# A change to a kernel

A Trainium2 kernel in raw Bass. Each change is traced through the code before it is run; then its result is given, and at the end why.

## The inputs

The reference program's inputs, by name, type and shape:

~~~text
r_dense_t: float32 [512, 256]
ids: int32 [512, 26]
tbl_0: float32 [1250, 64]
tbl_1: float32 [1000, 64]
tbl_2: float32 [12500, 64]
tbl_3: float32 [1000, 64]
tbl_4: float32 [1250, 64]
tbl_5: float32 [125000, 64]
tbl_6: float32 [1000, 64]
tbl_7: float32 [1000, 64]
tbl_8: float32 [1250, 64]
tbl_9: float32 [1250, 64]
tbl_10: float32 [125000, 64]
tbl_11: float32 [1250, 64]
tbl_12: float32 [1250, 64]
tbl_13: float32 [125000, 64]
tbl_14: float32 [12500, 64]
tbl_15: float32 [12500, 64]
tbl_16: float32 [1000, 64]
tbl_17: float32 [12500, 64]
tbl_18: float32 [1000, 64]
tbl_19: float32 [1000, 64]
tbl_20: float32 [12500, 64]
tbl_21: float32 [1000, 64]
tbl_22: float32 [12500, 64]
tbl_23: float32 [12500, 64]
tbl_24: float32 [1250, 64]
tbl_25: float32 [1250, 64]
W_top1: float32 [768, 512]
b_top1: float32 [512]
W_top2: float32 [512, 256]
b_top2: float32 [256]
W_top3: float32 [256, 1]
L0_rec_Wd: float32 [128, 256]
L0_rec_gd: float32 [128]
L0_rec_bd: float32 [128]
L0_rec_Ws: float32 [128, 64]
L0_rec_gs: float32 [128]
L0_rec_bs: float32 [128]
L0_rec_Wsi: float32 [32, 26]
L0_rec_gsi: float32 [32]
L0_rec_bsi: float32 [32]
L0_rec_Wl: float32 [512, 528]
L0_rec_gl: float32 [512]
L0_rec_bl: float32 [512]
~~~

## The kernel

This version passes the check below. Parts that the changes do not touch are left out, as marked.

~~~python
from contextlib import ExitStack
import numpy as np
import concourse.bass as bass
from concourse import mybir
ALU = mybir.AluOpType
ACT = mybir.ActivationFunctionType
AX = mybir.AxisListType
F32 = mybir.dt.float32
BF16 = mybir.dt.bfloat16
I32 = mybir.dt.int32
P = 128
EPS = 1e-5
B = 512
NT = 26
D = 64
E = 128
PR = 32
NI = PR + 1
DD = 256
MD = 512
USED = 384
H1, H2 = 512, 256
TILES = B // P
CH = NT * P // P
PAIRS = CH // 2
PERIOD = CH // 2
SPC = 6
SPB = 512 // PR
BANKS = P // SPB
J, G = 4, P // 4
IW = PR + 2
NZ = IW - 1
QA, QB = 4, 9
SUM_SLOT = divmod(1, QB)
DENSE_SUM_SLOT = divmod(NZ, QB)
CONST_SLOT = divmod(NZ + 1, QB)
GZ = 8
ZSTEPS = G // GZ
PARTS = 3
LAG_TURN, LAG_EMBED, LAG_PROJECT, LAG_SUM_BANK, LAG_NORM_BANK, LAG_Z, LAG_COPY_Z = 0, 1, 3, 4, 5, 6, 7
LAG_REGROUP_0 = (8, 9)
LAG_INTERACT, LAG_NORM_OUT, LAG_TURN_OUT = (8, 9), 9, 10
LAG_LAYER_1, LAG_LAYER_2 = (11, 12), 13
DENSE_AT = (2, 4, 6)
FOLD_AT = 4
FOLD_STEPS = -(-9 // 2)
DK, HK, ZK = DD // P, H1 // P, USED // P
CONSTS = {"ws": 2 * E, "gs": E, "wsi_t": PR, "wsi_rows": PERIOD * PR, "row_sample": PERIOD * SPC, "part_masks": 2 * PARTS, "bs": E, "eye": P, "gd": 1, "bd": 1,
          "gsi_p": 1, "gsi_q": QB, "bsi_col": P, "gl": ZK, "bl": ZK, "b1": HK, "b2": H2 // P, "w3": H2 // P}
VOCAB = [1250, 1000, 12500, 1000, 1250, 125000, 1000, 1000, 1250, 1250, 125000, 1250, 1250,
         125000, 12500, 12500, 1000, 12500, 1000, 1000, 12500, 1000, 12500, 12500, 1250, 1250]
def chunk_samples(c):
    return P * c // NT, (P * c + P - 1) // NT
def bank_pieces(k):
    half, kb = divmod(k, BANKS // 2)
    pieces = []
    for c in range(PERIOD):
        s0, s1 = chunk_samples(c)
        a, b = max(s0, SPB * kb), min(s1, SPB * kb + SPB - 1)
        if a <= b:
            pieces.append((half * PERIOD + c, a - s0, a - SPB * kb, b - a + 1))
    return pieces
def bank_after(u):
    return [k for k in range(BANKS) if bank_pieces(k)[-1][0] // 2 == u]
def z_after(u):
    return [k // 2 for k in bank_after(u) if k % 2]
def lagged(i, t, lag, own, before):
    if t >= lag:
        return [(i, t - lag)] if own else []
    return [(i - 1, t - lag + PAIRS)] if before else []
def behind(tile, n, depth):
    return not (isinstance(tile, int) and n < depth)
def build(nc, rows_at, tables, consts, dense, wl_slots, bsi_fold, w1, w2, y_out):
    with ExitStack() as ctx:
        def sb(name, shape, dt=F32):
            return ctx.enter_context(nc.sbuf_tensor(name, shape, dt))
        def psum(name, shape):
            return ctx.enter_context(nc.psum_tensor(name, shape, F32))
        def sem(name):
            return ctx.enter_context(nc.semaphore(name))
        consts_sb = sb("consts_sb", [P, sum(CONSTS.values())])
        def const(name, rows=P):
            names = list(CONSTS)
            at = sum(CONSTS[k] for k in names[:names.index(name)])
            return consts_sb[0:rows, at:at + CONSTS[name]]
# ... lines 86 to 89 left out
        row_sample = const("row_sample")
        wsit_raw, masks_sb = const("wsi_t", NT), const("part_masks", PARTS * PARTS)
# ... lines 92 to 99 left out
        ws_c = sb("ws_c", [P, 2, E])
        wsi_mean = sb("wsi_mean", [P, PERIOD])
        wsi_rows = sb("wsi_rows", [P, PERIOD, PR])
        wsi_c = sb("wsi_c", [P, PERIOD * SPC, PR])
        wsit_mean = sb("wsit_mean", [NT, 1])
        wsit_c = sb("wsit_c", [NT, PR])
# ... lines 106 to 128 left out
        x_t = sb("x_t", [P, TILES, G, J])
        emb = sb("emb", [P, CH, D])
        emb_t = sb("emb_t", [P, PAIRS, P])
        sq_junk = sb("sq_junk", [P, 2, E])
        y_var = sb("y_var", [P, CH])
        y_std = sb("y_std", [P, CH])
        y_rstd = sb("y_rstd", [P, CH])
        y_norm = sb("y_norm", [P, CH, E])
        proj_sq = sb("proj_sq", [P, 2, SPB * PR])
        p_var = sb("p_var", [P, BANKS, SPB])
# ... lines 139 to 145 left out
        o_std = sb("o_std", [P, 1])
        o_rstd = sb("o_rstd", [P, 1])
        o_hat = sb("o_hat", [P, USED])
        z_t = sb("z_t", [P, ZK, P])
        h1_t = sb("h1_t", [P, HK, P])
        h2_t = sb("h2_t", [P, H2 // P, P])
        y_sb = sb("y_sb", [1, TILES, G, J])
        ps_t = [psum(f"ps_t{r}", [P, P]) for r in range(2)]
        ps_y = [psum(f"ps_y{r}", [P, 2, E]) for r in range(2)]
        ps_p = [psum(f"ps_p{r}", [P, SPB * PR]) for r in range(2)]
        ps_z = psum("ps_z", [P, 512])
        ps_m = psum("ps_m", [P, 512])
        def y_bank(u):
            return ps_m[:, 0:2 * E].rearrange("p (r e) -> p r e", r=2) if u == PAIRS - 1 else ps_y[u % 2][:]
        rows_loaded = sem("rows_loaded")
        consts_loaded = sem("consts_loaded")
        x_loaded = sem("x_loaded")
        wl_loaded = sem("wl_loaded")
        top_loaded = sem("top_loaded")
        index_ready = sem("index_ready")
        dve_prep = sem("dve_prep")
        wsi_placed = sem("wsi_placed")
        eps_ready = sem("eps_ready")
        weights_ready = sem("weights_ready")
        sc_summed = sem("sc_summed")
        x_projected = sem("x_projected")
# ... lines 172 to 177 left out
        x_ready = sem("x_ready")
        gathered = [sem(f"gathered{c}") for c in range(CH)]
        pair_turned = sem("pair_turned")
        pair_copied = sem("pair_copied")
# ... lines 182 to 184 left out
        y_rstd_ready = sem("y_rstd_ready")
        y_normed = sem("y_normed")
        bank_projected = sem("bank_projected")
        bank_squared = sem("bank_squared")
        p_var_ready = sem("p_var_ready")
        p_std_ready = sem("p_std_ready")
        p_rstd_ready = sem("p_rstd_ready")
        p_hat_ready = sem("p_hat_ready")
        dense_summed = sem("dense_summed")
        sums_folded = sem("sums_folded")
        const_folded = sem("const_folded")
        z_ready = sem("z_ready")
        z_copied = sem("z_copied")
        z_moved = sem("z_moved")
        sums_taken = sem("sums_taken")
        x_summed = sem("x_summed")
        z_regrouped_act = sem("z_regrouped_act")
        z_regrouped_dve = sem("z_regrouped_dve")
        m_free = sem("m_free")
        o_ready = sem("o_ready")
        o_stats_ready = sem("o_stats_ready")
        o_mv_ready = sem("o_mv_ready")
        o_std_ready = sem("o_std_ready")
        o_rstd_ready = sem("o_rstd_ready")
        o_hat_ready = sem("o_hat_ready")
        o_turned = sem("o_turned")
# ... lines 211 to 217 left out
        DS_ROWS = slice(PR * DENSE_SUM_SLOT[0], PR * DENSE_SUM_SLOT[0] + PR)
        PLAIN_SLOTS = [qb for qb in range(QB) if qb not in (SUM_SLOT[1], DENSE_SUM_SLOT[1], CONST_SLOT[1])]
        REGROUP = ((slice(0, G - GZ), ZSTEPS - 1), (slice(G - GZ, G), ZSTEPS))
        ACT_JS, DVE_JS = (0, 1), (2, 3)
        REGROUPED_ACT = len(REGROUP) * QA * len(ACT_JS)
        REGROUPED_DVE = len(REGROUP) * QA * len(DVE_JS)
        WL_PIECE = 3
        HALVES = ((0, 7), (7, PAIRS))
# ... lines 226 to 245 left out
        def _(pool):
            halves = pool.alloc_register("halves")
            pool.reg_mov(halves, 1)
            def gather():
                for c in range(CH):
                    for half, (lo, hi) in enumerate(HALVES):
                        if c == 2 * lo:
                            pool.wait_ge(index_ready, halves)
                            pool.reg_add(halves, halves, 1)
                    pool.indirect_dma_start(
                        out=emb[:, c, :], out_offset=None, in_=tables,
                        in_offset=bass.IndirectOffsetOnAxis(
                            ap=tile_index[:, c:c + 1], axis=0),
                    ).then_inc(gathered[c], 16)
# ... lines 260 to 262 left out
        def _(act):
            def std_dense():
                act.wait_ge(x_stats_ready, TILES)
                nc.scalar.activation(x_std[:].rearrange("p (t a) -> p t a", a=1), x_mv[:, :, 1:2], ACT.Sqrt,
                                     bias=eps_sb[:, 0:1]).then_inc(x_std_ready, 1)
            def scale_dense():
                act.wait_ge(x_turned, 1)
                for t in range(TILES):
                    nc.scalar.activation(x_t[:, t].rearrange("p g j -> p j g"),
                                         ps_z[:, t * P:(t + 1) * P].rearrange("p (j g) -> p j g", j=J),
                                         ACT.Identity, bias=bd_sb[:, 0:1], scale=gd_sb[:, 0:1]
                                         ).then_inc(x_ready, 1)
            def copy_pair(i, t):
                n = PAIRS * i + t
                act.wait_ge(pair_turned, n + 1)
                if behind(i, t, 4):
                    act.wait_ge(pair_embedded, n - 3)
                nc.scalar.copy(emb_t[:, t, :], ps_t[t % 2][:]).then_inc(pair_copied, 1)
            def square_pair(i, t):
                n = PAIRS * i + t
                act.wait_ge(pair_embedded, n + 1)
                for r in range(2):
                    nc.scalar.activation(sq_junk[:, r, :], y_bank(t)[:, r, :], ACT.Square,
                                         scale=float(E) ** -0.5,
                                         accum_out=y_var[:, 2 * t + r:2 * t + r + 1]
                                         ).then_inc(y_squared, 1)
                act.wait_ge(y_squared, 2 * n + 2)
                if behind(i, t, 4):
                    act.wait_ge(y_rstd_ready, n - 3)
                nc.scalar.activation(y_std[:, 2 * t:2 * t + 2], y_var[:, 2 * t:2 * t + 2], ACT.Sqrt,
                                     bias=eps_sb[:, 0:1]).then_inc(y_std_ready, 1)
            def square_bank(i, k):
                m = BANKS * i + k
                act.wait_ge(bank_projected, m + 1)
                if behind(i, k, 2):
                    act.wait_ge(p_var_ready, m - 1)
                nc.scalar.activation(proj_sq[:, k % 2, :], ps_p[k % 2][:], ACT.Square,
                                     scale=float(PR) ** -0.5).then_inc(bank_squared, 1)
            def std_bank(i, k):
                m = BANKS * i + k
                act.wait_ge(p_var_ready, m + 1)
                if behind(i, k, 4):
                    act.wait_ge(p_rstd_ready, m - 3)
                nc.scalar.activation(p_std[:, k, :], p_var[:, k, :], ACT.Sqrt,
                                     bias=eps_sb[:, 0:1]).then_inc(p_std_ready, 1)
            def regroup_z(i, part, j):
                groups, steps = REGROUP[part]
                act.wait_ge(z_copied, ZSTEPS * i + steps)
                if part == 0 and behind(i, 0, 1):
                    act.wait_ge(o_ready, i)
                for qa in range(QA):
                    nc.scalar.copy(z_qp[PR * qa:PR * qa + PR, j, groups, :],
                                   z_jp[PR * j:PR * j + PR, qa, groups, :]
                                   ).then_inc(z_regrouped_act, 1)
            def std_out(i):
                act.wait_ge(o_mv_ready, i + 1)
                nc.scalar.activation(o_std[:], o_mv[:, 1:2], ACT.Sqrt,
                                     bias=eps_sb[:, 0:1]).then_inc(o_std_ready, 1)
            def scale_z(i):
                act.wait_ge(o_turned, i + 1)
                for c in range(ZK):
                    nc.scalar.activation(z_t[:, c, :], ps_m[:, c * P:(c + 1) * P], ACT.Identity,
                                         bias=bl_sb[:, c:c + 1], scale=gl_sb[:, c:c + 1]
                                         ).then_inc(z_t_ready, 1)
            def relu_1(i, part):
                n = HK // len(LAG_LAYER_1)
                act.wait_ge(h1_summed, len(LAG_LAYER_1) * i + part + 1)
                for c in range(n * part, n * part + n):
                    nc.scalar.activation(h1_t[:, c, :], ps_m[:, c * P:(c + 1) * P], ACT.Relu,
                                         bias=b1_sb[:, c:c + 1]).then_inc(h1_ready, 1)
            def relu_2(i):
                act.wait_ge(h2_summed, i + 1)
                for c in range(H2 // P):
                    nc.scalar.activation(h2_t[:, c, :], ps_m[:, c * P:(c + 1) * P], ACT.Relu,
                                         bias=b2_sb[:, c:c + 1]).then_inc(h2_ready, 1)
            def copy_y(i):
                act.wait_ge(y_summed, i + 1)
                nc.scalar.copy(y_sb[0:1, bass.ds(i, 1)].rearrange("p a g j -> p a j g"),
                               ps_m[0:1, 0:P].rearrange("p (a j g) -> p a j g", a=1, j=J)
                               ).then_inc(m_free, 1)
            def step(i, t, own, before):
                for tile, u in lagged(i, t, LAG_NORM_BANK, own, before):
                    for k in bank_after(u):
                        std_bank(tile, k)
                for tile, u in lagged(i, t, LAG_TURN, own, before):
                    copy_pair(tile, u)
                for tile, u in lagged(i, t, LAG_SUM_BANK, own, before):
                    for k in bank_after(u):
                        square_bank(tile, k)
                for tile, u in lagged(i, t, LAG_EMBED, own, before):
                    square_pair(tile, u)
                for n, lag in enumerate(LAG_REGROUP_0):
                    for tile, u in lagged(i, t, lag, own, before):
                        if z_after(u) == [ZSTEPS - 2]:
                            regroup_z(tile, 0, ACT_JS[n])
                for tile, u in lagged(i, t, LAG_COPY_Z, own, before):
                    if z_after(u) == [ZSTEPS - 1]:
                        for j in ACT_JS:
                            regroup_z(tile, 1, j)
                for part, lag in enumerate(LAG_LAYER_1):
                    for tile, u in lagged(i, t, lag, own, before):
                        if u == PAIRS - 1:
                            relu_1(tile, part)
                for lag, work in ((LAG_NORM_OUT, std_out), (LAG_TURN_OUT, scale_z),
                                  (LAG_LAYER_2, relu_2), (LAG_LAYER_2, copy_y)):
                    for tile, u in lagged(i, t, lag, own, before):
                        if u == PAIRS - 1:
                            work(tile)
            act.wait_ge(eps_ready, 1)
            nc.scalar.activation(warm_sb[:], eps_sb[:], ACT.Sqrt)
            for t in range(PAIRS):
                step(0, t, True, False)
                if t == DENSE_AT[1] - 1:
                    std_dense()
                if t == DENSE_AT[1] + 1:
                    scale_dense()
            with act.Fori(1, TILES) as i:
                for t in range(PAIRS):
                    step(i, t, True, True)
            for t in range(PAIRS):
                step(TILES, t, False, True)
        @block.vector
        def _(dve):
            chain = [0]
            def link(ins):
                chain[0] += 1
                ins.then_inc(dve_prep, 1)
                dve.wait_ge(dve_prep, chain[0])
            nc.vector.memset(eps_sb[:], EPS).then_inc(eps_ready, 1)
            dve.wait_ge(rows_loaded, 16)
            nc.vector.memset(row_index[:, TILES * CH:], 0)
            link(nc.vector.tensor_tensor(row_index[:, 0:TILES * CH], rows_sb[:, 0, :], rows_sb[:, 1, :], ALU.add))
            nc.vector.tensor_copy(tile_index[:], row_index[:, 0:CH]).then_inc(index_ready, len(HALVES))
            nc.vector.memset(z_jp[:, QA - 1, :, NZ - (QA - 1) * QB:QB], 1.0)
            nc.vector.memset(items[:, :, 1], 1.0)
            nc.vector.memset(ones_e[:], 1.0)
            nc.vector.memset(ones_sb[:], 1.0)
            dve.wait_ge(consts_loaded, 16)
            link(nc.vector.tensor_reduce(ws_mean[:], ws_raw[:], AX.X, ALU.add))
            link(nc.vector.tensor_scalar(ws_mean[:], ws_mean[:], 1.0 / E, None, ALU.mult))
            link(nc.vector.tensor_tensor(ws_c[:], ws_raw[:],
                                         ws_mean[:].rearrange("p (a b) -> p a b", b=1).broadcast_to([P, 2, E]),
                                         ALU.subtract))
            link(nc.vector.tensor_reduce(wsit_mean[:], wsit_raw[:], AX.X, ALU.add))
            link(nc.vector.tensor_scalar(wsit_mean[:], wsit_mean[:], 1.0 / PR, None, ALU.mult))
            link(nc.vector.tensor_scalar(wsit_c[:], wsit_raw[:], wsit_mean[:, 0:1], None, ALU.subtract))
            nc.vector.tensor_copy(wsit_mean[:], wsit_mean[:]).then_inc(weights_ready, 1)
            link(nc.vector.tensor_reduce(wsi_mean[:], wsi_raw, AX.X, ALU.add))
            link(nc.vector.tensor_scalar(wsi_mean[:], wsi_mean[:], 1.0 / PR, None, ALU.mult))
            link(nc.vector.tensor_tensor(wsi_rows[:], wsi_raw,
                                         wsi_mean[:].rearrange("p (a b) -> p a b", b=1).broadcast_to(
                                             [P, PERIOD, PR]), ALU.subtract))
            dve.wait_ge(sc_summed, 1)
            nc.vector.tensor_copy(sc_sb[:], ps_m[0:PARTS * PARTS, 0:PR]).then_inc(m_free, 1)
            dve.wait_ge(m_free, 1)
            def place_wsi(k):
                lo = bank_pieces(k - 1)[-1][0] + 1 if k else 0
                hi = bank_pieces(k)[-1][0] + 1
                blocks = slice(SPC * lo, SPC * hi)
                nc.vector.tensor_tensor(
                    wsi_c[:, blocks, :].rearrange("p (c s) q -> p c s q", s=SPC),
                    wsi_rows[:, lo:hi, :].rearrange("p c (s q) -> p c s q", s=1).broadcast_to(
                        [P, hi - lo, SPC, PR]),
                    row_sample[:, blocks].rearrange("p (c s q) -> p c s q", s=SPC, q=1).broadcast_to(
                        [P, hi - lo, SPC, PR]), ALU.mult).then_inc(wsi_placed, 1)
            def split_bias():
                sides = ((bs_sb, bs_parts, E), (sc_sb, sc_parts, PR))
                rest, total = [bs_sb, sc_sb[:]], [None, None]
                for q in range(PARTS):
                    for side, (_, _, n) in enumerate(sides):
                        last = nc.vector.tensor_copy(split_hi[:, side, q, 0:n], rest[side])
                    link(last)
                    for side, (_, dst, n) in enumerate(sides):
                        hi = split_hi[:, side, q, 0:n]
                        if q < PARTS - 1:
                            left = split_f[:, side, q, 0:n]
                            nc.vector.tensor_tensor(left, rest[side], hi, ALU.subtract)
                            rest[side] = left
                        mask = masks_sb[:, PARTS * side + q:PARTS * side + q + 1]
                        into = dst[:, 0:n] if q == PARTS - 1 else split_f[:, side, 2 + q, 0:n]
                        if q == 0:
                            last = nc.vector.tensor_scalar(into, hi, mask, None, ALU.mult)
                        else:
                            last = nc.vector.scalar_tensor_tensor(out=into, in0=hi, scalar=mask, in1=total[side],
                                                                  op0=ALU.mult, op1=ALU.add)
                        total[side] = into
                    link(last)
                nc.vector.tensor_copy(wsit_mean[:], wsit_mean[:]).then_inc(weights_ready, 1)
            def dense_stats():
                dve.wait_ge(x_projected, 1)
                for t in range(TILES):
                    nc.vector.bn_stats(x_stats[:, t, :], ps_m[:, t * E:(t + 1) * E]).then_inc(x_counted, 1)
                for t in range(TILES):
                    dve.wait_ge(x_counted, t + 1)
                    nc.vector.bn_aggr(x_mv[:, t, :], x_stats[:, t, :]).then_inc(x_stats_ready, 1)
            def dense_norm():
                dve.wait_ge(x_std_ready, 1)
                nc.vector.reciprocal(x_rstd[:], x_std[:]).then_inc(x_rstd_ready, 1)
                dve.wait_ge(x_rstd_ready, 1)
                for t in range(TILES):
                    nc.vector.tensor_scalar(x_hat[:, t, :], ps_m[:, t * E:(t + 1) * E], x_mv[:, t, 0:1],
                                            x_rstd[:, t:t + 1], ALU.subtract, ALU.mult).then_inc(x_hat_ready, 1)
            def sum_dense():
                dve.wait_ge(dense_summed, 1)
                nc.vector.tensor_copy(dense_sum[:].rearrange("p t g -> p (t g)"), ps_z[:, 0:B // J]
                                      ).then_inc(x_summed, 1)
                dve.wait_ge(x_summed, 1)
            def take_sums():
                dve.wait_ge(wl_loaded, 16 * (QB // WL_PIECE + 1))
                link(nc.vector.tensor_scalar(gsi_pq[:], gsi_q_sb[:], gsi_p_sb[:, 0:1], None, ALU.mult))
                link(nc.vector.tensor_scalar(bsi_col_sb[:], bsi_col_sb[:], float(E) / 2, None, ALU.mult))
                dve.wait_ge(sums_folded, 1)
                link(nc.vector.tensor_copy(sum_raw[:], ps_m[0:PR, :]))
                link(scale_wl((SUM_SLOT[1], DENSE_SUM_SLOT[1], CONST_SLOT[1])))
                (qa, qb) = SUM_SLOT
                nc.vector.tensor_scalar(wl_sb[PR * qa:PR * qa + PR, qb, :], sum_raw[:], gsi_p_sb[0:PR, 0:1],
                                        None, ALU.mult)
                nc.vector.tensor_copy(wl_sb[DS_ROWS, DENSE_SUM_SLOT[1], :], ps_m[DS_ROWS]
                                      ).then_inc(sums_taken, 1)
            def scale_wl(slots):
                for qb in slots:
                    last = nc.vector.tensor_scalar(wl_sb[:, qb, :], wl_sb[:, qb, :], gsi_pq[:, qb:qb + 1], None,
                                                   ALU.mult)
                return last
            def take_const():
                dve.wait_ge(const_folded, 1)
                nc.vector.tensor_copy(wl_sb[DS_ROWS, CONST_SLOT[1], :], ps_m[DS_ROWS]).then_inc(m_free, 1)
            def norm_pair(i, t):
                n = PAIRS * i + t
                dve.wait_ge(y_std_ready, n + 1)
                nc.vector.reciprocal(y_rstd[:, 2 * t:2 * t + 2], y_std[:, 2 * t:2 * t + 2]
                                     ).then_inc(y_rstd_ready, 1)
                dve.wait_ge(y_rstd_ready, n + 1)
                if t >= 8:
                    dve.wait_ge(bank_projected, BANKS * i + 1)
                elif behind(i, t, PAIRS):
                    reader = max(k for k in range(BANKS) if bank_pieces(k)[0][0] <= 2 * t + 1)
                    dve.wait_ge(bank_projected, BANKS * (i - 1) + reader + 1)
                for r in range(2):
                    c = 2 * t + r
                    nc.vector.scalar_tensor_tensor(out=y_norm[:, c, :], in0=y_bank(t)[:, r, :],
                                                   scalar=y_rstd[:, c:c + 1], in1=gs_sb[:],
                                                   op0=ALU.mult, op1=ALU.mult).then_inc(y_normed, 1)
            def sum_bank(i, k):
                m = BANKS * i + k
                dve.wait_ge(bank_squared, m + 1)
                if behind(i, k, 4):
                    dve.wait_ge(p_std_ready, m - 3)
                nc.vector.tensor_reduce(p_var[:, k, :],
                                        proj_sq[:, k % 2, :].rearrange("p (s q) -> p s q", q=PR),
                                        AX.X, ALU.add).then_inc(p_var_ready, 1)
            def norm_bank(i, k):
                m = BANKS * i + k
                dve.wait_ge(p_std_ready, m + 1)
                nc.vector.reciprocal(p_rstd[:, k, :], p_std[:, k, :]).then_inc(p_rstd_ready, 1)
                s = k // 2
                if s >= ZSTEPS // 2:
                    dve.wait_ge(z_ready, ZSTEPS * i + 1)
                elif behind(i, s, ZSTEPS):
                    dve.wait_ge(z_ready, ZSTEPS * (i - 1) + s + 1)
                if k % 2 == 0:
                    nc.vector.tensor_copy(
                        items[:, k * SPB:(k + 2) * SPB, 0],
                        x_t[:, bass.ds(i, 1), s * GZ:(s + 1) * GZ].rearrange("p a g j -> p (a g j)"))
                dve.wait_ge(p_rstd_ready, m + 1)
                nc.vector.tensor_tensor(
                    items[:, k * SPB:(k + 1) * SPB, 2:IW], ps_p[k % 2][:].rearrange("p (s q) -> p s q", q=PR),
                    p_rstd[:, k, :].rearrange("p (s q) -> p s q", q=1).broadcast_to([P, SPB, PR]),
                    ALU.mult).then_inc(p_hat_ready, 1)
            def copy_z(i, s):
                dve.wait_ge(z_ready, ZSTEPS * i + s + 1)
                if s == 0 and behind(i, s, ZSTEPS):
                    dve.wait_ge(z_regrouped_act, REGROUPED_ACT * i)
                    dve.wait_ge(z_regrouped_dve, REGROUPED_DVE * i)
                z = ps_z[:, 0:GZ * NZ].rearrange("p (g q) -> p g q", q=NZ)
                full = (QA - 1) * QB
                nc.vector.tensor_copy(z_jp[:, DENSE_SUM_SLOT[0], s * GZ:(s + 1) * GZ, DENSE_SUM_SLOT[1]],
                                      dense_sum[:, bass.ds(i, 1), s * GZ:(s + 1) * GZ].rearrange("p a g -> p (a g)"))
                nc.vector.tensor_copy(z_jp[:, 0:QA - 1, s * GZ:(s + 1) * GZ, :],
                                      z[:, :, 0:full].rearrange("p g (a b) -> p a g b", b=QB))
                nc.vector.tensor_copy(z_jp[:, QA - 1, s * GZ:(s + 1) * GZ, 0:NZ - full],
                                      z[:, :, full:NZ]).then_inc(z_copied, 1)
            def regroup_z(i, part, j):
                groups, steps = REGROUP[part]
                dve.wait_ge(z_copied, ZSTEPS * i + steps)
                for qa in range(QA):
                    nc.vector.tensor_copy(z_qp[PR * qa:PR * qa + PR, j, groups, :],
                                          z_jp[PR * j:PR * j + PR, qa, groups, :]
                                          ).then_inc(z_regrouped_dve, 1)
            def norm_out(i):
                dve.wait_ge(o_ready, i + 1)
                nc.vector.bn_stats(o_stats[:], ps_m[:]).then_inc(o_stats_ready, 1)
                counted = i + 1 if isinstance(i, int) else dve.snap(i + 1)
                dve.wait_ge(o_stats_ready, 1)
                dve.wait_ge(o_stats_ready, counted)
                nc.vector.bn_aggr(o_mv[:], o_stats[:]).then_inc(o_mv_ready, 1)
                dve.wait_ge(o_std_ready, i + 1)
                nc.vector.reciprocal(o_rstd[:], o_std[:]).then_inc(o_rstd_ready, 1)
                dve.wait_ge(o_rstd_ready, i + 1)
                nc.vector.tensor_scalar(o_hat[:], ps_m[:, 0:USED], o_mv[:, 0:1], o_rstd[:, 0:1],
                                        ALU.subtract, ALU.mult).then_inc(o_hat_ready, 1)
            def renew_index(i, half):
                lo, hi = HALVES[half]
                dve.wait_ge(pair_turned, PAIRS * i + hi)
                nc.vector.tensor_copy(tile_index[:, 2 * lo:2 * hi],
                                      row_index[:, bass.ds((i + 1) * CH + 2 * lo, 2 * (hi - lo))]
                                      ).then_inc(index_ready, 1)
            def step(i, t, own, before):
                for tile, u in lagged(i, t, LAG_NORM_BANK, own, before):
                    for k in bank_after(u):
                        norm_bank(tile, k)
                for tile, u in lagged(i, t, LAG_COPY_Z, own, before):
                    for s in z_after(u):
                        copy_z(tile, s)
                        if s == ZSTEPS - 1:
                            for j in DVE_JS:
                                regroup_z(tile, 1, j)
                for tile, u in lagged(i, t, LAG_EMBED, own, before):
                    for half, (lo, hi) in enumerate(HALVES):
                        if u == hi - 1:
                            renew_index(tile, half)
                for tile, u in lagged(i, t, LAG_SUM_BANK, own, before):
                    for k in bank_after(u):
                        sum_bank(tile, k)
                for tile, u in lagged(i, t, LAG_EMBED, own, before):
                    norm_pair(tile, u)
                for n, lag in enumerate(LAG_REGROUP_0):
                    for tile, u in lagged(i, t, lag, own, before):
                        if z_after(u) == [ZSTEPS - 2]:
                            regroup_z(tile, 0, DVE_JS[n])
                for tile, u in lagged(i, t, LAG_NORM_OUT, own, before):
                    if u == PAIRS - 1:
                        norm_out(tile)
            for t in range(PAIRS):
                if t == LAG_NORM_BANK + 1:
                    dve.wait_ge(x_ready, TILES)
                step(0, t, True, False)
                if t < BANKS // 2:
                    place_wsi(t)
                if t == LAG_EMBED:
                    split_bias()
                if t == DENSE_AT[0]:
# ... lines 605 to 607 left out
                if t == DENSE_AT[2]:
                    sum_dense()
                if t == FOLD_AT + FOLD_STEPS - 1:
                    take_sums()
                if t == FOLD_AT + FOLD_STEPS:
                    link(scale_wl(PLAIN_SLOTS[:len(PLAIN_SLOTS) // 2]))
                if t == FOLD_AT + FOLD_STEPS + 1:
                    link(scale_wl(PLAIN_SLOTS[len(PLAIN_SLOTS) // 2:]))
                if t == FOLD_AT + FOLD_STEPS + 2:
                    take_const()
            with dve.Fori(1, TILES) as i:
                for t in range(PAIRS):
                    step(i, t, True, True)
            for t in range(PAIRS):
                step(TILES, t, False, True)
        @block.tensor
        def _(pe):
            pe.wait_ge(weights_ready, 1)
            nc.tensor.matmul(ps_m[0:PARTS * PARTS, 0:PR], ones_sb[:], wsit_c[:],
                             start=True, stop=True).then_inc(sc_summed, 1)
            def project_dense():
                pe.wait_ge(x_loaded, 16)
                pe.wait_ge(m_free, 1)
                for t in range(TILES):
                    for c in range(DK):
                        mm = nc.tensor.matmul(ps_m[:, t * E:(t + 1) * E], dense_sb[:, c, t * P:(t + 1) * P],
                                              wd_sb[:, c, :], start=(c == 0), stop=(c == DK - 1))
                mm.then_inc(x_projected, 1)
            def turn_dense():
                pe.wait_ge(x_hat_ready, TILES)
                for t in range(TILES):
                    mm = nc.tensor.transpose(ps_z[:, t * P:(t + 1) * P], x_hat[:, t, :], eye_sb[:])
                mm.then_inc(x_turned, 1)
            def sum_dense():
                pe.wait_ge(x_ready, TILES)
                for j in range(J):
                    mm = nc.tensor.matmul(ps_z[PR * j:PR * j + PR, 0:B // J].rearrange("p (t g) -> p t g", g=G),
                                          ones_e[:], x_t[:, :, :, j], start=True, stop=True)
                mm.then_inc(dense_summed, 1)
            def turn_pair(i, t):
                n = PAIRS * i + t
                for c in (2 * t, 2 * t + 1):
                    pe.wait_ge(gathered[c], 16 * (i + 1))
                if behind(i, t, 2):
                    pe.wait_ge(pair_copied, n if t == 0 else n - 1)
                nc.tensor.transpose(ps_t[t % 2][:], emb[:, 2 * t:2 * t + 2, :].rearrange("p a b -> p (a b)"),
                                    eye_sb[:]).then_inc(pair_turned, 1)
            def embed_pair(i, t):
                n = PAIRS * i + t
                pe.wait_ge(pair_copied, n + 1)
                if t == PAIRS - 1:
                    pe.wait_ge(m_free, i + 2)
                elif behind(i, t, 2):
                    pe.wait_ge(y_normed, 2 * (n - 2 if t < 2 else n - 1))
                nc.tensor.matmul(y_bank(t), emb_t[:, t, :], ws_c[:], start=True, stop=True
                                 ).then_inc(pair_embedded, 1)
            def project_bank(i, k):
                m = BANKS * i + k
                pieces = bank_pieces(k)
                pe.wait_ge(y_normed, CH * i + pieces[-1][0] + 1)
                if isinstance(i, int) and i == 0 and k < BANKS // 2:
                    pe.wait_ge(wsi_placed, k + 1)
                if behind(i, k, 2):
                    pe.wait_ge(p_hat_ready, m - 1)
                out = ps_p[k % 2][:].rearrange("p (s q) -> p s q", q=PR)
                nc.tensor.matmul(out, bs_parts[:], sc_parts[:].rearrange("p (s q) -> p s q", s=1).broadcast_to(
                    [PARTS * PARTS, SPB, PR]), start=True, stop=True, skip_group_check=True)
                for c, b0, o0, nb in pieces:
                    mm = nc.tensor.matmul(out[:, o0:o0 + nb, :], y_norm[:, c, :],
                                          wsi_c[:, SPC * (c % PERIOD) + b0:SPC * (c % PERIOD) + b0 + nb, :],
                                          start=False, stop=True, skip_group_check=True)
                mm.then_inc(bank_projected, 1)
            def z_step(i, s):
                pe.wait_ge(p_hat_ready, BANKS * i + 2 * s + 2)
                if behind(i, s, 1):
                    pe.wait_ge(z_copied, ZSTEPS * i + s)
                for g in range(GZ):
                    for j in range(J):
                        b = J * (s * GZ + g) + j
                        mm = nc.tensor.matmul(ps_z[PR * j:PR * j + PR, g * NZ:(g + 1) * NZ],
                                              items[:, b, 2:IW], items[:, b, 0:NZ], start=True, stop=True)
                mm.then_inc(z_ready, 1)
            def fold_sums(qb):
                if qb == 0:
                    pe.wait_ge(wl_loaded, 16 * (QB // WL_PIECE + 1))
                mm = nc.tensor.matmul(ps_m[:], bsi_fold_sb[:, qb, :], wl_sb[:, qb, :],
                                      start=(qb == 0), stop=(qb == QB - 1))
                if qb == QB - 1:
                    mm.then_inc(sums_folded, 1)
            def fold_const():
                pe.wait_ge(sums_taken, 1)
                nc.tensor.matmul(ps_m[:], bsi_col_sb[:], sum_raw[:], start=True, stop=True
                                 ).then_inc(const_folded, 1)
            def interact(i, part):
                if part == 0:
                    pe.wait_ge(z_regrouped_act, REGROUPED_ACT * (i + 1))
                    pe.wait_ge(z_regrouped_dve, REGROUPED_DVE * (i + 1))
                n = -(-QB // len(LAG_INTERACT))
                for q in range(n * part, min(n * part + n, QB)):
                    mm = nc.tensor.matmul(ps_m[:], z_qp[:, :, :, q].rearrange("p j g -> p (j g)"),
                                          wl_sb[:, q, :], start=(q == 0), stop=(q == QB - 1))
                if q == QB - 1:
                    mm.then_inc(o_ready, 1)
            def turn_out(i):
                pe.wait_ge(o_hat_ready, i + 1)
                for c in range(ZK):
                    mm = nc.tensor.transpose(ps_m[:, c * P:(c + 1) * P], o_hat[:, c * P:(c + 1) * P], eye_sb[:])
                mm.then_inc(o_turned, 1)
            def layer_1(i, part):
                n = HK // len(LAG_LAYER_1)
                if part == 0:
                    pe.wait_ge(z_t_ready, ZK * (i + 1))
                else:
                    pe.wait_ge(h1_ready, HK * i + n * part)
                for m in range(n * part, n * part + n):
                    for c in range(ZK + DK):
                        rhs = z_t[:, c, :] if c < ZK else dense_sb[:, c - ZK, bass.ds(i * P, P)]
                        mm = nc.tensor.matmul(ps_m[:, m * P:(m + 1) * P], w1_sb[:, c, m * P:(m + 1) * P], rhs,
                                              start=(c == 0), stop=(c == ZK + DK - 1))
                mm.then_inc(h1_summed, 1)
            def layer_2(i):
                pe.wait_ge(h1_ready, HK * (i + 1))
                for m in range(H2 // P):
                    for c in range(HK):
                        mm = nc.tensor.matmul(ps_m[:, m * P:(m + 1) * P], w2_sb[:, c, m * P:(m + 1) * P],
                                              h1_t[:, c, :], start=(c == 0), stop=(c == HK - 1))
                mm.then_inc(h2_summed, 1)
            def layer_3(i):
                pe.wait_ge(h2_ready, H2 // P * (i + 1))
                for c in range(H2 // P):
                    mm = nc.tensor.matmul(ps_m[0:1, 0:P], w3_sb[:, c:c + 1], h2_t[:, c, :],
                                          start=(c == 0), stop=(c == H2 // P - 1))
                mm.then_inc(y_summed, 1)
            def step(i, t, own, before):
                for tile, u in lagged(i, t, LAG_TURN, own, before):
                    turn_pair(tile, u)
                for tile, u in lagged(i, t, LAG_EMBED, own, before):
                    embed_pair(tile, u)
                for tile, u in lagged(i, t, LAG_PROJECT, own, before):
                    for k in bank_after(u):
                        project_bank(tile, k)
                for lag, work in ((LAG_TURN_OUT, turn_out), (LAG_LAYER_2, layer_2)):
                    for tile, u in lagged(i, t, lag, own, before):
                        if u == PAIRS - 1:
                            work(tile)
                for tile, u in lagged(i, t, LAG_Z, own, before):
                    for s in z_after(u):
                        z_step(tile, s)
                for part, lag in enumerate(LAG_INTERACT):
                    for tile, u in lagged(i, t, lag, own, before):
                        if u == PAIRS - 1:
                            interact(tile, part)
                for part, lag in enumerate(LAG_LAYER_1):
                    for tile, u in lagged(i, t, lag, own, before):
                        if u == PAIRS - 1:
                            layer_1(tile, part)
                for tile, u in lagged(i, t, LAG_LAYER_2, own, before):
                    if u == PAIRS - 1:
                        layer_3(tile)
            for t in range(PAIRS):
                if t == LAG_PROJECT + 1:
                    pe.wait_ge(weights_ready, 2)
                if t == LAG_Z + 3:
                    pe.wait_ge(x_summed, 1)
                step(0, t, True, False)
                if t == DENSE_AT[0] - 1:
# ... lines 774 to 781 left out
                if t == FOLD_AT + FOLD_STEPS + 1:
                    fold_const()
            pe.wait_ge(top_loaded, 48)
            with pe.Fori(1, TILES) as i:
                for t in range(PAIRS):
# ... lines 787 to 789 left out
def kernel(**inputs):
# ... lines 791 to 795 left out
    rows = np.stack([a["ids"].reshape(-1), np.tile(base, B)])
# ... lines 797 to 800 left out
    def k_major(w, k):
        return np.ascontiguousarray(w.reshape(k, P, -1).transpose(1, 0, 2))
# ... lines 803 to 807 left out
    consts["gs"] = np.tile(a["L0_rec_gs"], (P, 1))
    consts["bs"] = np.tile(a["L0_rec_bs"], (PARTS * PARTS, 1))
    wsi_t = np.ascontiguousarray(a["L0_rec_Wsi"].T)
    wsi_rows = np.zeros((P, PERIOD, PR), np.float32)
    row_sample = np.zeros((P, PERIOD, SPC), np.float32)
# ... lines 813 to 823 left out
    gsi_q = np.ones((QA * QB, PR), np.float32)
# ... lines 825 to 836 left out
    consts["gsi_p"] = np.ascontiguousarray(np.tile(gsi, QA).reshape(P, 1))
# ... lines 838 to 868 left out
    args = [nc.dram_tensor(f"in_{k}", v.shape, mybir.dt.from_np(v.dtype), kind="ExternalInput").ap()
            for k, v in arrays.items()]
    y_out = nc.dram_tensor("y_out", (1, B), F32, kind="ExternalOutput").ap()
# ... lines 872 to 875 left out
~~~

## The check

Each version is built for the chip and then run in the instruction-level simulator with its race detector on. The run must end, and the outputs must be finite and agree with the reference within bounds. A version can fail by a data race, a semaphore race, a deadlock, NaN or inf, wrong values, a read of memory that it has not written, or a refusal by the build. The simulator fills memory that was never written with NaN and refuses most reads of bytes that still belong to an earlier tile. The race detector takes semaphore waits and drains, with what follows from them, as order. Queue order serves between TensorE's matmuls and transposes, except in the row-tile case below; on another engine it does not order a compute instruction's write after an earlier compute instruction's read, whatever the distance. It also counts as data races, when nothing orders them, two engines on one PSUM bank and 32-partition quadrant, reads included; two matmuls from different row tiles of one tiling mode into one bank and quadrant; and two Pool instructions in which different Q7 cores both read or both write the same 16 partitions, the cores being counted from each operand's start partition. A wait on an engine's compute instruction covers its earlier compute instructions. Most reads of SBUF or PSUM bytes last written under another tensor's name are refused, padding included.

## Change 1, to the kernel above

~~~diff
--- before.py
+++ after.py
@@ -37,16 +37,21 @@
 GZ = 8
 ZSTEPS = G // GZ
 PARTS = 3
-LAG_TURN, LAG_EMBED, LAG_PROJECT, LAG_SUM_BANK, LAG_NORM_BANK, LAG_Z, LAG_COPY_Z = 0, 1, 3, 4, 5, 6, 7
+LAG_TURN, LAG_EMBED, LAG_NORM_PAIR, LAG_PROJECT = 0, 1, 2, 3
+LAG_SUM_BANK, LAG_NORM_BANK, LAG_Z, LAG_COPY_Z = 4, 5, 6, 7
 LAG_REGROUP_0 = (8, 9)
-LAG_INTERACT, LAG_NORM_OUT, LAG_TURN_OUT = (8, 9), 9, 10
-LAG_LAYER_1, LAG_LAYER_2 = (11, 12), 13
+LAG_INTERACT = (8, 9)
+LAG_NORM_OUT, LAG_TURN_OUT = 9, 10
+LAG_LAYER_1 = (11, 12)
+LAG_LAYER_2 = 13
+Y_TRIPLE = 6
 DENSE_AT = (2, 4, 6)
 FOLD_AT = 4
-FOLD_STEPS = -(-9 // 2)
+FOLD_STEPS = -(-QB // 2)
 DK, HK, ZK = DD // P, H1 // P, USED // P
-CONSTS = {"ws": 2 * E, "gs": E, "wsi_t": PR, "wsi_rows": PERIOD * PR, "row_sample": PERIOD * SPC, "part_masks": 2 * PARTS, "bs": E, "eye": P, "gd": 1, "bd": 1,
-          "gsi_p": 1, "gsi_q": QB, "bsi_col": P, "gl": ZK, "bl": ZK, "b1": HK, "b2": H2 // P, "w3": H2 // P}
+CONSTS = {"ws": 2 * E, "gs": E, "wsi_t": PR, "wsi_rows": PERIOD * PR, "row_sample": PERIOD * SPC,
+          "part_masks": 2 * PARTS, "bs": E, "eye": P, "gd": 1, "bd": 1, "gsi_p": 1,
+          "gsi_q": QB, "bsi_col": P, "gl": ZK, "bl": ZK, "b1": HK, "b2": H2 // P, "w3": H2 // P}
 VOCAB = [1250, 1000, 12500, 1000, 1250, 125000, 1000, 1000, 1250, 1250, 125000, 1250, 1250,
          125000, 12500, 12500, 1000, 12500, 1000, 1000, 12500, 1000, 12500, 12500, 1250, 1250]
 def chunk_samples(c):
@@ -155,8 +160,16 @@
         ps_p = [psum(f"ps_p{r}", [P, SPB * PR]) for r in range(2)]
         ps_z = psum("ps_z", [P, 512])
         ps_m = psum("ps_m", [P, 512])
-        def y_bank(u):
-            return ps_m[:, 0:2 * E].rearrange("p (r e) -> p r e", r=2) if u == PAIRS - 1 else ps_y[u % 2][:]
+        def y_place(i, u):
+            if isinstance(i, int) and i == 0:
+                return 2 if u == PAIRS - 1 else u % 2
+            return 2 if u == PAIRS - 1 else u % 3 if u < Y_TRIPLE else u % 2
+        def y_bank(i, u):
+            place = y_place(i, u)
+            return ps_m[:, 0:2 * E].rearrange("p (r e) -> p r e", r=2) if place == 2 else ps_y[place][:]
+        def y_before(i, u):
+            return next(d for d in range(1, PAIRS)
+                        if y_place(i if d <= u else 1, (u - d) % PAIRS) == y_place(i, u))
         rows_loaded = sem("rows_loaded")
         consts_loaded = sem("consts_loaded")
         x_loaded = sem("x_loaded")
@@ -195,7 +208,6 @@
         const_folded = sem("const_folded")
         z_ready = sem("z_ready")
         z_copied = sem("z_copied")
-        z_moved = sem("z_moved")
         sums_taken = sem("sums_taken")
         x_summed = sem("x_summed")
         z_regrouped_act = sem("z_regrouped_act")
@@ -282,7 +294,7 @@
                 n = PAIRS * i + t
                 act.wait_ge(pair_embedded, n + 1)
                 for r in range(2):
-                    nc.scalar.activation(sq_junk[:, r, :], y_bank(t)[:, r, :], ACT.Square,
+                    nc.scalar.activation(sq_junk[:, r, :], y_bank(i, t)[:, r, :], ACT.Square,
                                          scale=float(E) ** -0.5,
                                          accum_out=y_var[:, 2 * t + r:2 * t + r + 1]
                                          ).then_inc(y_squared, 1)
@@ -405,8 +417,8 @@
                                          ALU.subtract))
             link(nc.vector.tensor_reduce(wsit_mean[:], wsit_raw[:], AX.X, ALU.add))
             link(nc.vector.tensor_scalar(wsit_mean[:], wsit_mean[:], 1.0 / PR, None, ALU.mult))
-            link(nc.vector.tensor_scalar(wsit_c[:], wsit_raw[:], wsit_mean[:, 0:1], None, ALU.subtract))
-            nc.vector.tensor_copy(wsit_mean[:], wsit_mean[:]).then_inc(weights_ready, 1)
+            nc.vector.tensor_scalar(wsit_c[:], wsit_raw[:], wsit_mean[:, 0:1], None, ALU.subtract
+                                    ).then_inc(weights_ready, 1)
             link(nc.vector.tensor_reduce(wsi_mean[:], wsi_raw, AX.X, ALU.add))
             link(nc.vector.tensor_scalar(wsi_mean[:], wsi_mean[:], 1.0 / PR, None, ALU.mult))
             link(nc.vector.tensor_tensor(wsi_rows[:], wsi_raw,
@@ -446,8 +458,9 @@
                             last = nc.vector.scalar_tensor_tensor(out=into, in0=hi, scalar=mask, in1=total[side],
                                                                   op0=ALU.mult, op1=ALU.add)
                         total[side] = into
-                    link(last)
-                nc.vector.tensor_copy(wsit_mean[:], wsit_mean[:]).then_inc(weights_ready, 1)
+                    if q < PARTS - 1:
+                        link(last)
+                last.then_inc(weights_ready, 1)
             def dense_stats():
                 dve.wait_ge(x_projected, 1)
                 for t in range(TILES):
@@ -500,7 +513,7 @@
                     dve.wait_ge(bank_projected, BANKS * (i - 1) + reader + 1)
                 for r in range(2):
                     c = 2 * t + r
-                    nc.vector.scalar_tensor_tensor(out=y_norm[:, c, :], in0=y_bank(t)[:, r, :],
+                    nc.vector.scalar_tensor_tensor(out=y_norm[:, c, :], in0=y_bank(i, t)[:, r, :],
                                                    scalar=y_rstd[:, c:c + 1], in1=gs_sb[:],
                                                    op0=ALU.mult, op1=ALU.mult).then_inc(y_normed, 1)
             def sum_bank(i, k):
@@ -568,6 +581,8 @@
                                       row_index[:, bass.ds((i + 1) * CH + 2 * lo, 2 * (hi - lo))]
                                       ).then_inc(index_ready, 1)
             def step(i, t, own, before):
+                for tile, u in lagged(i, t, LAG_NORM_PAIR, own, before):
+                    norm_pair(tile, u)
                 for tile, u in lagged(i, t, LAG_NORM_BANK, own, before):
                     for k in bank_after(u):
                         norm_bank(tile, k)
@@ -584,8 +599,6 @@
                 for tile, u in lagged(i, t, LAG_SUM_BANK, own, before):
                     for k in bank_after(u):
                         sum_bank(tile, k)
-                for tile, u in lagged(i, t, LAG_EMBED, own, before):
-                    norm_pair(tile, u)
                 for n, lag in enumerate(LAG_REGROUP_0):
                     for tile, u in lagged(i, t, lag, own, before):
                         if z_after(u) == [ZSTEPS - 2]:
@@ -657,9 +670,9 @@
                 pe.wait_ge(pair_copied, n + 1)
                 if t == PAIRS - 1:
                     pe.wait_ge(m_free, i + 2)
-                elif behind(i, t, 2):
-                    pe.wait_ge(y_normed, 2 * (n - 2 if t < 2 else n - 1))
-                nc.tensor.matmul(y_bank(t), emb_t[:, t, :], ws_c[:], start=True, stop=True
+                elif behind(i, t, y_before(i, t)):
+                    pe.wait_ge(y_normed, 2 * (n - y_before(i, t) + 1))
+                nc.tensor.matmul(y_bank(i, t), emb_t[:, t, :], ws_c[:], start=True, stop=True
                                  ).then_inc(pair_embedded, 1)
             def project_bank(i, k):
                 m = BANKS * i + k
@@ -702,6 +715,8 @@
                 if part == 0:
                     pe.wait_ge(z_regrouped_act, REGROUPED_ACT * (i + 1))
                     pe.wait_ge(z_regrouped_dve, REGROUPED_DVE * (i + 1))
+                    if not isinstance(i, int):
+                        pe.wait_ge(y_normed, CH * (i + 1) + 2 * Y_TRIPLE)
                 n = -(-QB // len(LAG_INTERACT))
                 for q in range(n * part, min(n * part + n, QB)):
                     mm = nc.tensor.matmul(ps_m[:], z_qp[:, :, :, q].rearrange("p j g -> p (j g)"),
~~~

### Trace

1. Hunks in diff order.
 - Constants: the lag tuples are re-split, `LAG_NORM_PAIR = 2` and `Y_TRIPLE = 6` are new, `FOLD_STEPS` is written with `QB`, and `CONSTS` is re-wrapped.
 - `y_bank` takes `(i, u)`; `y_place` and `y_before` are new (ps_y0, ps_y1, ps_m).
 - The declaration of `z_moved` goes.
 - `square_pair` reads `y_bank(i, t)`.
 - `weights_ready` moves from a dummy copy onto the `wsit_c` write, and in `split_bias` onto `last`.
 - `norm_pair` reads `y_bank(i, t)` and moves to lag 2, first in the DVE step.
 - `embed_pair` waits by `y_before`.
 - `interact` gets a wait on `y_normed`.

2. Constants. `QB` is 9, so `FOLD_STEPS` stays 5. The other lags keep their values and the `CONSTS` order is the same. `z_moved` has no use in the printed lines; some lines are left out (partly left out: kernel), so nothing more can be said.

3. Places. TILES=4, PAIRS=13, CH=26. Tile 0 as an int: u%2, pair 12 in ps_m (place 2). Other tiles, u=0..12: 0,1,2,0,1,2,0,1,0,1,0,1,2. In the first loop trip, tile 0 appears as the non-int `i - 1`. Do its late pairs then get another bank? Embed and square at t=0 take pair 12 (place 2 either way); norm at t=0 takes pair 11, giving 11%2=1 either way, and at t=1 pair 12. Writer and readers agree.

4. `y_before`. Tile ≥1: u=0 looks back over 12 (2), 11 (1), 10 (0), giving 3; u=1 gives 3 (pair 11); u=2 gives 3 (pair 12); u=3 to 7 give 3; u=8 to 11 give 2. Pair 12 never calls it. The wait `2 * (n - y_before(i, t) + 1)` covers both halves of pair n-d. First trip: n=13 waits 22 (pair 10, place 0 in tile 0 too), n=14 waits 24 (pair 11), n=15 waits 26 (pair 12 in ps_m). Tile 0: u=0,1 are not behind; u=2 has d=2 and waits 2. The last loop trip, tile 3, u=11: n=50 waits 98, pair 48. Every reuse of a bank waits for its previous reader; `norm_pair` itself waited for `y_std_ready`, so the ACT square is covered too.

5. ps_m has other users. Does pair 2 or 5 of tile i meet them? Pair 2 is embedded at PE t=3 and pair 5 at t=6. Tile i-1's `interact` comes at t=7 and 8, norm_out at 8, turn_out at 9, layers at 10 to 12, and `copy_y` at 12. Before pair 2, pair 12 of tile i-1 has been normed, and that pair was embedded only after `m_free` i+1 (for tile i-1), so copy_y of tile i-2 is finished. At tile 0 the value 2 needs both the sc copy and `take_const`; the dense and fold uses of ps_m are past before the loop.

6. On the other side, `interact` overwrites ps_m. For tile i-1 it waits `CH * (i + 1) + 2 * Y_TRIPLE` with its own i, that is 26·i+12 for the loop's i: pairs 0 to 5 of tile i normed. At i=1 that is 38, at i=3 it is 90, below the 104 total. Pair 5 is the last before pair 12 to use ps_m. In the tail the tile is int 3 and the wait is skipped, but no later pairs exist; pair 12 of tile 3 is behind the z chain (project, p_hat, z, regroup). No bank collision remains.

7. Can the new waits lock? PE t=7 interact needs DVE norm_pair(5), first in DVE step 7; that needs ACT square_pair(5) at step 6, which needs PE embed at t=6. DVE steps up to 6 need PE no later: copy_z(3) at DVE t=6 needs z_step at PE t=5. DVE norm_out at t=8 needs PE t=8; PE embed(7) there needs pair 4, DVE t=6. PE embed(8) at t=9 needs pair 6, at the top of DVE t=8. No cycle.

8. The move of norm_pair by one step. `bank_after`: u=1,3,4,6,8,9,11,12 for banks 0 to 7. PE projects at u+3, the norm is at u+2: earlier. Bank k needs p_hat of bank k-2: bank 2 at PE t=7 needs bank 0 at DVE t=6; bank 3 at 9 needs 8; bank 5 at 12 needs 11; bank 7 at 15 needs 14. `norm_pair` with t≥8 waits for bank 0 of its own tile: DVE t=10 against PE t=4. For t=7 of a later tile the reader is bank 4 of the tile before, PE t=11 there. Prologue: PE embed(2) at t=3 needs pair 0 at DVE t=2, before dense_stats; bank 0 at PE t=4 needs pair 1 at DVE t=3. ACT's `y_rstd_ready` n-3 needs pair u-4, DVE t=u-2, against ACT t=u+1. All run forward. The PE dense calls are left out (partly left out: kernel); the printed DVE and ACT ones keep their places.

9. y_norm overwriting. The waits travel inside `norm_pair`, so moving the call keeps them. y_rstd of the tile before was read by DVE itself; many later self-waits on `y_rstd_ready` lie between, and a wait covers the engine's earlier instructions.

10. `weights_ready`. The first increment now sits on the `wsit_c` write, and a wait on it covers `ones_sb` and the linked `ws_c`. The lost link: does DVE read `wsit_c` or rewrite `wsit_mean` later? Neither, in printed lines. The chain counter counts only links, so the numbers stay right. In `split_bias`, stages q=0,1 stay linked; at q=2 `last` is the sc_parts write, and bs_parts is the instruction before it, so PE's wait for 2 covers both. PE makes that wait at t=4, just before bank 0. `last` is not linked at q=2, so it gets one increment. The two increments are ordered by the links between, and PE's matmul (`sc_summed`) precedes the second: no wait is ambiguous.

11. Operand legality. The pair matmul writes 256 fp32 columns, 1 KiB of ps_m's 2 KiB bank, as pair 12 did. DVE takes a single PSUM tensor there, which the Trainium skill's PSUM page allows. No new buffer is allocated.

12. Weighing. No fault found. The riskiest access is pair 5 of the next tile in ps_m just ahead of `interact`; `pe.wait_ge(y_normed, CH * (i + 1) + 2 * Y_TRIPLE)` closes it, and the m_free wait closes the far side. The forecast is that the version should pass, with the left-out lines as the remaining doubt.

Verdict before the run: it passes the check (chance of passing: 90 in 100).

### Result

The version passed the check.

## Why change 1 passed

A near version deadlocked:

~~~text
DeadlockException: Deadlock detected!
simulate(): machine quiescent with 34 timeline(s) still parked — deadlock:
  core 0 I-1450: parked on SemWait { wait: SyncWait { sync_type: semaphore, id: 118, ant_name: Some("x_ready"), wait_mode: sem_ge_imm, wait_value: Some(4), wait_reg: None }, receive_overhead_ns: 29 }
  core 0 I-212: parked on SemWait { wait: SyncWait { sync_type: semaphore, id: 154, ant_name: Some("p_var_ready"), wait_mode: sem_ge_imm, wait_value: Some(1), wait_reg: None }, receive_overhead_ns: 8 }
[cut]
~~~

From that version to this one (the hunks that bear on the fault; 9 others are left out):

~~~diff
--- before.py
+++ after.py
@@ -38,14 +38,19 @@
 ZSTEPS = G // GZ
 PARTS = 3
-LAG_TURN, LAG_EMBED, LAG_PROJECT, LAG_SUM_BANK, LAG_NORM_BANK, LAG_Z, LAG_COPY_Z = 0, 1, 3, 4, 4, 5, 6
-LAG_REGROUP_0 = (7, 8)
-LAG_INTERACT, LAG_NORM_OUT, LAG_TURN_OUT = (7, 8), 8, 9
-LAG_LAYER_1, LAG_LAYER_2 = (10, 11), 12
+LAG_TURN, LAG_EMBED, LAG_NORM_PAIR, LAG_PROJECT = 0, 1, 2, 3
+LAG_SUM_BANK, LAG_NORM_BANK, LAG_Z, LAG_COPY_Z = 4, 5, 6, 7
+LAG_REGROUP_0 = (8, 9)
+LAG_INTERACT = (8, 9)
+LAG_NORM_OUT, LAG_TURN_OUT = 9, 10
+LAG_LAYER_1 = (11, 12)
+LAG_LAYER_2 = 13
+Y_TRIPLE = 6
 DENSE_AT = (2, 4, 6)
 FOLD_AT = 4
-FOLD_STEPS = -(-9 // 2)
+FOLD_STEPS = -(-QB // 2)
 DK, HK, ZK = DD // P, H1 // P, USED // P
-CONSTS = {"ws": 2 * E, "gs": E, "wsi_t": PR, "wsi_rows": PERIOD * PR, "row_sample": PERIOD * SPC, "part_masks": 2 * PARTS, "bs": E, "eye": P, "gd": 1, "bd": 1,
-          "gsi_p": 1, "gsi_q": QB, "bsi_col": P, "gl": ZK, "bl": ZK, "b1": HK, "b2": H2 // P, "w3": H2 // P}
+CONSTS = {"ws": 2 * E, "gs": E, "wsi_t": PR, "wsi_rows": PERIOD * PR, "row_sample": PERIOD * SPC,
+          "part_masks": 2 * PARTS, "bs": E, "eye": P, "gd": 1, "bd": 1, "gsi_p": 1,
+          "gsi_q": QB, "bsi_col": P, "gl": ZK, "bl": ZK, "b1": HK, "b2": H2 // P, "w3": H2 // P}
 VOCAB = [1250, 1000, 12500, 1000, 1250, 125000, 1000, 1000, 1250, 1250, 125000, 1250, 1250,
          125000, 12500, 12500, 1000, 12500, 1000, 1000, 12500, 1000, 12500, 12500, 1250, 1250]
@@ -342,14 +354,14 @@
                                ).then_inc(m_free, 1)
             def step(i, t, own, before):
+                for tile, u in lagged(i, t, LAG_NORM_BANK, own, before):
+                    for k in bank_after(u):
+                        std_bank(tile, k)
+                for tile, u in lagged(i, t, LAG_TURN, own, before):
+                    copy_pair(tile, u)
                 for tile, u in lagged(i, t, LAG_SUM_BANK, own, before):
                     for k in bank_after(u):
                         square_bank(tile, k)
-                for tile, u in lagged(i, t, LAG_TURN, own, before):
-                    copy_pair(tile, u)
                 for tile, u in lagged(i, t, LAG_EMBED, own, before):
                     square_pair(tile, u)
-                for tile, u in lagged(i, t, LAG_NORM_BANK, own, before):
-                    for k in bank_after(u):
-                        std_bank(tile, k)
                 for n, lag in enumerate(LAG_REGROUP_0):
                     for tile, u in lagged(i, t, lag, own, before):
@@ -569,7 +582,9 @@
                                       ).then_inc(index_ready, 1)
             def step(i, t, own, before):
-                for tile, u in lagged(i, t, LAG_SUM_BANK, own, before):
+                for tile, u in lagged(i, t, LAG_NORM_PAIR, own, before):
+                    norm_pair(tile, u)
+                for tile, u in lagged(i, t, LAG_NORM_BANK, own, before):
                     for k in bank_after(u):
-                        sum_bank(tile, k)
+                        norm_bank(tile, k)
                 for tile, u in lagged(i, t, LAG_COPY_Z, own, before):
                     for s in z_after(u):
~~~

The easiest place to break is the prologue, where the dense work is threaded between pair steps. DVE has `if t == LAG_NORM_BANK + 1:` followed by `dve.wait_ge(x_ready, TILES)`. ACT gives those four increments in `scale_dense()`, after its `step(0, t, True, False)` at t = 5. So nothing in ACT's steps 0 to 5 may need DVE work behind that wait.

In the near version `LAG_SUM_BANK` and `LAG_NORM_BANK` were both 4. DVE stopped ahead of its step 5. Bank 0 ends in pair 1, so its `sum_bank` (1 + 4) was in that step. ACT's step 5 also held `std_bank` of bank 0, which waits for `p_var_ready` 1 before `scale_dense` is reached. The message prints both ends: `x_ready` at 4 and `p_var_ready` at 1. Where `std_bank` stands inside the step does not matter, since either place precedes `scale_dense`.

With `LAG_NORM_BANK` at 5, DVE waits ahead of step 6, after `sum_bank` of bank 0, and ACT meets `std_bank` in step 6, after `scale_dense`. The rule is in the code: a wait must not precede, on its own engine, work that the awaited increment needs. The kernel before change 1 had 5 already. The change's own new sharing of ps_m is ordered ahead of `interact` by `pe.wait_ge(y_normed, CH * (i + 1) + 2 * Y_TRIPLE)`; leaving that out is not run.

On a chip. No chip run of this version is shown, and a pass in the simulator leaves that open.

The trace in hindsight. Steps 3 to 7 decided the outcome: the recounted places, the distances of 3 and 2, the waits of 22 and 98, and 38 to 90 for `interact` agree with the code. Steps 2 and 8 touch the near version's cycle only by noting that the lags "keep their values" and that the printed DVE and ACT dense calls "keep their places"; neither sets `x_ready` against `std_bank`. Step 2 (`z_moved`) and step 8 (the PE dense calls) rested partly on left-out lines. The pass settles both for the simulator: the build needed no `z_moved`, and the prologue ran through.

To carry over. When a pipeline lag changes, recheck each one-off prologue wait whose step is computed from that lag against the step where the other engine makes its increments, and look for a step in which both engines hold the work the other needs.
